# A change to a kernel

A Trainium2 kernel in raw Bass. Each change is traced through the code before it is run; then its result is given, and at the end why.

## The inputs

From the reference program:

~~~python
kernel_name = 'mk_decoder_postln_d1_seqx_r4_f02ba1'
~~~

The reference program's inputs, by name, type and shape:

~~~text
x: float32 [16, 256, 256]
ctx_1024: float32 [16, 256, 256]
itok_BxSx2_0_63: int32 [16, 256, 2]
L0_attn_qkv_weight: float32 [768, 256]
L0_attn_proj_weight: float32 [256, 256]
L0_attn_proj_bias: float32 [256]
L0_xattn_Wq: float32 [256, 256]
L0_xattn_Wk: float32 [256, 256]
L0_xattn_Wv: float32 [256, 256]
L0_xattn_Wo: float32 [256, 256]
L0_xattn_bo: float32 [256]
L0_ffn_U1: float32 [256, 64]
L0_ffn_V1: float32 [64, 1024]
L0_ffn_b1: float32 [1024]
L0_ffn_U2: float32 [1024, 64]
L0_ffn_V2: float32 [64, 256]
L0_ffn_b2: float32 [256]
~~~

## The kernel

This version passes the check below. Parts that the changes do not touch are left out, as marked.

~~~python
from contextlib import ExitStack
import numpy as np
import concourse.bass as bass
from concourse import mybir
F32 = mybir.dt.float32
F32R = mybir.dt.float32r
F16 = mybir.dt.float16
I32 = mybir.dt.int32
U32 = mybir.dt.uint32
ALU = mybir.AluOpType
ACT = mybir.ActivationFunctionType
AX = mybir.AxisListType
P = 128
B, T, C = 16, 256, 256
TT = T // P
CC = C // P
H1, D1 = 32, 8
G1 = P // D1
H2, D2 = 16, 16
HG = 6
NG = -(-H2 // HG)
QR = HG * D2
HEADS = [h for g in range(CC) for h in range(8 * g, 8 * g + HG)] + [h for h in range(H2) if h % 8 >= HG]
NQ = 8
HC = 4
HP = 32
VW = P + G1
R, F = 64, 1024
FB = 512
NFB = B * T // FB
NF = F // P
SCALE = float(D2) ** -0.5
LN_EPS = 1e-5
DEN_EPS = 1e-15
MAX_UNIT = 256.0
MAX_CLAMP = 1.6e7
MAGIC = 1.5 * 2.0 ** 23
TWO_PI = 2 * np.pi
PI_A = 6.28125
PI_B = float(np.float32(np.float32((TWO_PI - PI_A) * 2 ** 20).round() / 2 ** 20))
PI_C = float(np.float32(TWO_PI - PI_A - PI_B))
HALF_PI = float(np.float32(np.pi / 2))
PI_LOW = 3.1415925
def wait(eng, sem, value):
    if not isinstance(value, int) or value > 0:
        eng.wait_ge(sem, value)
def build(nc, a):
    ctx = ExitStack()
    with ctx:
        def sb(name, shape, dt=F32):
            return ctx.enter_context(nc.sbuf_tensor(name, shape, dt))
        def pb(name, shape, dt=F32):
            return ctx.enter_context(nc.psum_tensor(name, shape, dt))
        def sem(name):
            return ctx.enter_context(nc.semaphore(name))
        def parts(name, shape):
            return sb(name + "_h", shape, F32R), sb(name + "_l", shape, F32R)
# ... lines 58 to 73 left out
        vk_mask = sb("vk_mask", [P, CC, VW])
# ... lines 75 to 89 left out
        x_fm = sb("x_fm", [P, 2, CC, T])
        c_fm = sb("c_fm", [P, 2, CC, T])
        x_tm = sb("x_tm", [P, 2, TT, C])
        xs_fm = parts("xs_fm", [P, CC, T])
        cs_fm = parts("cs_fm", [P, CC, T])
        q1_fm = sb("q1_fm", [P, CC, T])
        kv1_tm = sb("kv1_tm", [P, TT, 2 * CC, VW])
        vk_sb = sb("vk_sb", [P, CC, VW])
# ... lines 98 to 147 left out
        SC = [pb(f"SC{i}", [P, HC, T]) for i in range(2)]
        FR = [pb(f"FR{i}", [P, 512]) for i in range(2)]
        BK = [pb(f"BK{i}", [P, 512]) for i in range(2)]
# ... lines 151 to 156 left out
        s_x_fm = [sem(f"s_x_fm{i}") for i in range(2)]
# ... lines 158 to 165 left out
        s_x_hi, s_xs, s_c_hi, s_cs = map(sem, ("s_x_hi", "s_xs", "s_c_hi", "s_cs"))
# ... lines 167 to 169 left out
        s_q1_mm, s_kv1_mm, s_k2_mm, s_v2_mm, s_vk_mm, s_lin_mm = map(
            sem, ("s_q1_mm", "s_kv1_mm", "s_k2_mm", "s_v2_mm", "s_vk_mm", "s_lin_mm"))
        s_lint_mm, s_proj_mm, s_x1t_mm, s_q2_mm = map(sem, ("s_lint_mm", "s_proj_mm", "s_x1t_mm", "s_q2_mm"))
        s_s1_mm, s_shift_mm, s_s2_mm, s_pv_mm = map(sem, ("s_s1_mm", "s_shift_mm", "s_s2_mm", "s_pv_mm"))
        s_ot_mm, s_att_mm, s_wo_mm, s_x2t_mm, s_p_mm = map(
            sem, ("s_ot_mm", "s_att_mm", "s_wo_mm", "s_x2t_mm", "s_p_mm"))
        s_h_mm, s_u2_mm, s_ff_mm = map(sem, ("s_h_mm", "s_u2_mm", "s_ff_mm"))
        s_q1_ev, s_kv1_ev, s_k2_ev, s_v2_ev, s_vk_ev, s_lin_ev = map(
            sem, ("s_q1_ev", "s_kv1_ev", "s_k2_ev", "s_v2_ev", "s_vk_ev", "s_lin_ev"))
        s_lint_ev, s_proj_ev, s_x1t_ev, s_q2_ev = map(sem, ("s_lint_ev", "s_proj_ev", "s_x1t_ev", "s_q2_ev"))
        s_max, s_shift_ev, s_exp, s_pv_ev = map(sem, ("s_max", "s_shift_ev", "s_exp", "s_pv_ev"))
        s_att_ev, s_attt_ev, s_wo_ev, s_x2t_ev, s_p_ev = map(
            sem, ("s_att_ev", "s_attt_ev", "s_wo_ev", "s_x2t_ev", "s_p_ev"))
# ... lines 183 to 187 left out
        s_shift_part, s_shift = sem("s_shift_part"), sem("s_shift")
        s_rden2 = sem("s_rden2")
        s_st1, s_mv1, s_ve1 = sem("s_st1"), sem("s_mv1"), sem("s_ve1")
        s_st2, s_mv2, s_ve2 = sem("s_st2"), sem("s_mv2"), sem("s_ve2")
# ... lines 192 to 195 left out
        def wait_apart(eng, sem, value):
            wait(eng, sem, value)
            eng.sem_inc(s_apart, 1)
        N_W_REST = 9
        N_ONES, N_ZEROS = 3, 7
        N_K_DMA = H2
        LAST = B - 1
        def flat(ap):
            return ap.rearrange("p a b -> p (a b)")
# ... lines 205 to 209 left out
        N_STAGED = [16, 16, 16, 16, 32, 32]
        N_MAIN = 4
        block = ctx.enter_context(nc.Block())
        @block.sync
        def _(sp):
            def load_x(m, par):
                wait(sp, s_xs, m - 1)
                sp.dma_start(x_fm[:, par], a["x_fm"][bass.ds(m, 1)].rearrange("o p c t -> (o p) c t")
                             ).then_inc(s_x_fm[par], 16)
                wait(sp, s_cs, m - 1)
                sp.dma_start(c_fm[:, par], a["c_fm"][bass.ds(m, 1)].rearrange("o p c t -> (o p) c t")
                             ).then_inc(s_c_fm[par], 16)
                wait(sp, s_xb, m - 1)
                sp.dma_start(x_tm[:, par], a["x_tm"][bass.ds(m, 1)].rearrange("o p c t -> (o p) c t")
                             ).then_inc(s_x_tm[par], 16)
            def place_k(n, par):
                wait_apart(sp, s_k_rope, n + 1)
                wait(sp, s_s2_mm, NQ * (n - 1))
                for i, h in enumerate(HEADS):
                    src, dst = D2 * (h % 8), D2 * (i % HG)
                    sp.dma_start(k_blk[par][dst:dst + D2, i, :], k_rope[src:src + D2, par, h // 8, :]
                                 ).then_inc(s_k_placed[par], 16)
            def stage_in(k, dst, name):
                sp.dma_start(dst, a[name]).then_inc(s_stage[k], 16)
            stage_in(0, split[0][0], "w_qkv1")
            load_x(0, 0)
            for c in range(2):
                sp.dma_start(pos[64 * c:64 * c + 64], a["pos"][c].unsqueeze(0).broadcast_to([4, B, T])
                             ).then_inc(s_pos, 16)
            sp.dma_start(vk_mask[:], a["vk_mask"]).then_inc(s_front_const, 16)
            stage_in(1, split[1][0], "w_v2")
            sp.dma_start(ident[:], a["ident"]).then_inc(s_front_const, 16)
# ... lines 242 to 259 left out
            sp.wait_ge(s_tab_out, 16 * 8)
            for i, dst in enumerate((cos_t, sin_t)):
                sp.dma_start(dst[:], a["rope"][i].rearrange("c h f n -> (c h f) n").unsqueeze(0)
                             .broadcast_to([8, D2, B * T])).then_inc(s_tab_in, 16)
            sp.wait_ge(s_zeros, N_ZEROS)
            place_k(0, 0)
            def keep(p, par):
                sp.wait_ge(s_x2b, p + 2)
                sp.dma_start(a["x2"][bass.ds(p, 1)].rearrange("o p t c -> (o p) t c"), x2b[:, par]
                             ).then_inc(s_x2_out, 16)
                wait_apart(sp, s_x2_out, 16 * (p + 1))
            def step(b, par, ahead=True, tail=True):
                if ahead:
                    load_x(b + 2, par)
                place_k(b + 1, 1 - par)
                if tail:
                    keep(b - 1, 1 - par)
            step(0, 0, tail=False)
            with sp.Fori(0, 6) as i:
                step(2 * i + 1, 1)
                step(2 * i + 2, 0)
            step(B - 3, 1)
            step(B - 2, 0, ahead=False)
            keep(LAST - 1, 0)
            keep(LAST, 1)
            def fetch(i, h):
                sp.dma_start(x2_blk[:, h], a["x2"][bass.ds(2 * i + h, 1)].rearrange("o p t c -> (o p) t c")
                             ).then_inc(s_x2_in[h], 16)
            def ffn_block(i, more=True):
                for h in range(2):
                    if more:
                        sp.wait_ge(s_y3, 2 * i + h + 3)
                        fetch(i + 1, h)
                for h in range(2):
                    sp.wait_ge(s_y, 4 * i + 2 * h + 2)
                    sp.dma_start(a["out"][bass.ds(2 * i + h, 1)].rearrange("o p t c -> (o p) t c"),
                                 y_out[:, h]).then_inc(s_out[h], 16)
# ... lines 297 to 302 left out
            for h in range(2):
                sp.wait_ge(s_out[h], 16 * NFB)
        @block.gpsimd
        def _(pool):
            def split_in(m, h, par, src, dst, loaded, used, s_hi, s_lo):
                wait(pool, loaded[par], 16 * (h + 1))
                wait_apart(pool, *used)
                hi, lo, x = flat(dst[0][:]), flat(dst[1][:]), flat(src[:, par])
                pool.tensor_scalar(hi, x, 1.0, 0.0, ALU.mult, ALU.add).then_inc(s_hi, 1)
                pool.wait_ge(s_hi, m + 1)
                pool.tensor_tensor(lo, x, hi.bitcast(F32), ALU.subtract).then_inc(s_lo, 1)
            def split_x(m, h, par):
                split_in(m, h, par, x_fm, xs_fm, s_x_fm, (s_kv1_mm, 2 * m), s_x_hi, s_xs)
            def split_c(m, h, par):
                split_in(m, h, par, c_fm, cs_fm, s_c_fm, (s_v2_mm, m), s_c_hi, s_cs)
            def residual_bias(m, h, par):
                pool.wait_ge(s_x_tm[par], 16 * (h + 1))
                wait(pool, s_proj_ev, m)
                pool.tensor_tensor(xb_tm[:], x_tm[:, par], b_p1[:].unsqueeze(1).broadcast_to([P, TT, C]),
                                   ALU.add).then_inc(s_xb, 1)
            def rope_k(n, h, par):
                cos, sin = (t[:, bass.ds(n * T, T)].unsqueeze(1).broadcast_to([P, CC, T]) for t in (cos_t, sin_t))
                pool.wait_ge(s_k2_ev, n + 1)
                pool.tensor_tensor(k_cos[:], k16[:], cos, ALU.mult).then_inc(s_k_part, 1)
                pool.wait_ge(s_k_rot, n + 1)
                pool.tensor_tensor(k_sin[:], k_rot[:], sin, ALU.mult).then_inc(s_k_part, 1)
                wait(pool, s_k_placed[par], 16 * N_K_DMA * h)
                pool.wait_ge(s_k_part, 2 * n + 2)
                pool.tensor_tensor(k_rope[:, par], k_cos[:], k_sin[:], ALU.add).then_inc(s_k_rope, 1)
            def norm1(n):
                pool.wait_ge(s_ve1, 2 * n + 2)
                pool.tensor_tensor(rs1[:], ve1[:], minus_half[:], ALU.pow).then_inc(s_rs1, 1)
                wait_apart(pool, s_rs1, n + 1)
                for t in range(TT):
                    pool.tensor_scalar(x1_tm[:, t], y1[:, t], nm1[:, t:t + 1], rs1[:, t:t + 1],
                                       ALU.add, ALU.mult).then_inc(s_x1, 1)
            def residual2(n, par):
                pool.wait_ge(s_x1, 2 * n + 2)
                wait(pool, s_wo_ev, n - 1)
                pool.tensor_tensor(x1b[:, par], x1_tm[:], b_o2[:].unsqueeze(1).broadcast_to([P, TT, C]),
                                   ALU.add).then_inc(s_x1b, 1)
            def rstd2(p):
                pool.wait_ge(s_ve2, p + 1)
                pool.tensor_tensor(rs2[:], ve2[:], minus_half[:], ALU.pow).then_inc(s_rs2, 1)
            def keep_x2(p, par):
                pool.wait_ge(s_x2, 2 * p + 2)
                if isinstance(p, int):
                    wait(pool, s_x2_out, 16 * (p - 1))
                pool.tensor_tensor(x2b[:, par], x2_tm[:],
                                   b_ff2[:].unsqueeze(1).broadcast_to([P, TT, C]), ALU.add).then_inc(s_x2b, 1)
            def step(b, h, h_ahead, par, front=True, tail=True, ahead=True):
                if front:
                    rope_k(b + 1, h, 1 - par)
                if ahead:
                    split_x(b + 2, h_ahead, par)
                    split_c(b + 2, h_ahead, par)
                if tail:
                    rstd2(b - 1)
                if front:
                    norm1(b + 1)
                if tail:
                    keep_x2(b - 1, 1 - par)
                if front:
                    residual2(b + 1, 1 - par)
                if ahead:
                    residual_bias(b + 2, h_ahead, par)
            pool.sem_inc(s_x2b, 1)
            pool.memset(minus_half[:], -0.5).then_inc(s_half, 1)
            pool.memset(kv1_tm[:], 1.0).then_inc(s_ones, 1)
            split_x(0, 0, 0)
            split_c(0, 0, 0)
# ... lines 374 to 386 left out
            for k in (4, 5):
                pool.wait_ge(s_w_hi, k + 1)
                src, hi, lo = split[k]
                pool.tensor_tensor(lo, src, hi.bitcast(F32), ALU.subtract).then_inc(s_ff_lo, 1)
            step(0, 0, 1, 0, tail=False)
            with pool.Fori(0, 6) as i:
                step(2 * i + 1, i + 1, i + 1, 1)
                step(2 * i + 2, i + 1, i + 2, 0)
            step(B - 3, (B - 2) // 2, (B - 1) // 2, 1)
            step(B - 2, (B - 1) // 2, None, 0, ahead=False)
            step(LAST, None, None, 1, front=False, ahead=False)
            rstd2(LAST)
            keep_x2(LAST, 1)
            def norm3(i):
                for h in range(2):
                    pool.wait_ge(s_ve3, 4 * i + 2 * h + 2)
                    pool.tensor_tensor(rs3[:, h], ve3[:, h], minus_half[:], ALU.pow).then_inc(s_rs3, 1)
                    wait_apart(pool, s_rs3, 2 * i + h + 1)
                    if not isinstance(i, int) or i > 0:
                        wait_apart(pool, s_out[h], 16 * i)
                    for t in range(TT):
                        pool.tensor_scalar(y_out[:, h, t], y3[:, h, t], nm3[:, h, t:t + 1], rs3[:, h, t:t + 1],
                                           ALU.add, ALU.mult).then_inc(s_y, 1)
# ... lines 410 to 413 left out
        def _(act):
# ... lines 415 to 419 left out
            def weights_hi(k):
                act.wait_ge(s_stage[k], N_STAGED[k])
                src, hi, _ = split[k]
                act.activation(hi, src, ACT.Copy).then_inc(s_w_hi, 1)
            weights_hi(0)
            act.wait_ge(s_ang, 8)
            act.activation(tab[:, 0], red[:, 1], ACT.Sin).then_inc(s_tab, 1)
            act.activation(tab[:, 1], red[:, 0], ACT.Sin).then_inc(s_tab, 1)
            act.activation(tab[:, 2], red[:, 0], ACT.Sin, scale=-1.0).then_inc(s_tab, 1)
            act.preload_act_table(ACT.Exp)
            for k in range(1, N_MAIN):
                weights_hi(k)
            act.wait_ge(s_ones, N_ONES)
            def ev_q1(n):
                act.wait_ge(s_q1_mm, n + 1)
                act.activation(q1_fm[:].rearrange("p c t -> p (c t)"), FR[0][:], ACT.Relu).then_inc(s_q1_ev, 1)
            def ev_kv1(n, t):
                act.wait_ge(s_kv1_mm, 2 * n + t + 1)
                act.activation(kv1_tm[:, t, :, 0:P], FR[1 - t][:].rearrange("p (c e) -> p c e", e=P),
                               ACT.Relu).then_inc(s_kv1_ev, 1)
            def ev_v2(n, par):
                act.wait_ge(s_v2_mm, n + 1)
                act.activation(v_aug[par][:, :, :, 0:D2],
                               BK[0][:].rearrange("p (t h d) -> p t h d", t=TT, h=H2),
                               ACT.Copy).then_inc(s_v2_ev, 1)
            def ev_k2(n):
                act.wait_ge(s_k2_mm, n + 1)
                wait(act, s_k_rope, n)
                act.activation(flat(k16[:]), BK[0][:], ACT.Copy).then_inc(s_k2_ev, 1)
            def ev_q2(n):
                act.wait_ge(s_q2_mm, n + 1)
                wait(act, s_q_rope, n)
                act.activation(flat(q16[:]), FR[1][:], ACT.Copy).then_inc(s_q2_ev, 1)
            def ev_pv(b):
                act.wait_ge(s_pv_mm, NQ * (b + 1))
                act.activation(o_fm[:, 2:4].rearrange("p q t -> p (q t)"), BK[1][:], ACT.Copy).then_inc(s_pv_ev, 1)
            def ev_lint(n):
                act.wait_ge(s_lint_mm, n + 1)
                act.activation(lin_fm[:].rearrange("p c t -> p (c t)"), FR[0][:], ACT.Copy).then_inc(s_lint_ev, 1)
            def ev_att(p):
                act.wait_ge(s_att_mm, p + 1)
                act.activation(att_fm[:].rearrange("p c t -> p (c t)"), BK[0][:], ACT.Copy).then_inc(s_attt_ev, 1)
            def ev_x1(n):
                act.wait_ge(s_x1t_mm, n + 1)
                act.activation(flat(x1_fm[0][:]), FR[0][:], ACT.Copy).then_inc(s_x1_hi, 1)
            def ev_x2t(p):
                act.wait_ge(s_x2t_mm, p + 1)
                act.activation(x2_fm[:].rearrange("p c t -> p (c t)"), FR[0][:], ACT.Copy).then_inc(s_x2t_ev, 1)
            def ev_p(p):
                act.wait_ge(s_p_mm, p + 1)
                act.activation(p_hi[R:P], FR[1][R:P, 0:T], ACT.Copy).then_inc(s_p_hi, 1)
                act.activation(p_fm[0:R, bass.ds(p * T, T)], FR[1][0:R, 0:T], ACT.Copy).then_inc(s_p_hi, 1)
            def exp_chunk(b, j):
                act.wait_ge(s_s2_mm, NQ * b + j + 1)
                wait(act, s_pv_mm, NQ * b + j - 3)
                act.activation(probs[:, j % 4], SC[j % 2][:], ACT.Exp, scale=SCALE).then_inc(s_exp, 1)
            def step(b, par, front=True, tail=True):
                if front:
                    ev_k2(b + 1)
                    ev_q1(b + 1)
                    ev_kv1(b + 1, 0)
                    ev_kv1(b + 1, 1)
                if tail:
                    ev_att(b - 1)
                if front:
                    ev_v2(b + 1, 1 - par)
                    ev_lint(b + 1)
                for j in range(NQ):
                    exp_chunk(b, j)
                    if j == 5 and front:
                        ev_x1(b + 1)
                    if j == 6:
                        if front:
                            ev_q2(b + 1)
                        if tail:
                            ev_x2t(b - 1)
                if tail:
                    ev_p(b - 1)
                ev_pv(b)
            act.sem_inc(s_x2t_ev, 1)
            ev_q1(0)
            ev_kv1(0, 0)
            ev_kv1(0, 1)
            ev_k2(0)
            ev_v2(0, 0)
            ev_lint(0)
            ev_x1(0)
            ev_q2(0)
            for k in range(N_MAIN, len(split)):
                weights_hi(k)
            act.wait_ge(s_tab_out, 16 * 8)
            act.wait_ge(s_w_lo, N_MAIN)
            act.wait_ge(s_ff_lo, 2)
            step(0, 0, tail=False)
            with act.Fori(0, 7) as i:
                step(2 * i + 1, 1)
                step(2 * i + 2, 0)
            step(LAST, 1, front=False)
            ev_att(LAST)
            ev_x2t(LAST)
            ev_p(LAST)
            act.sem_inc(s_gelu, 4)
            def gelu(i, f):
                wait(act, s_u2_mm, NF * i + f + 1)
                act.wait_ge(s_h_mm, NF * i + f + 1)
                act.activation(gel[:, f % 4], SC[f % 4 // 2][:].rearrange("p h t -> p (h t)")[
                    :, FB * (f % 2):FB * (f % 2) + FB], ACT.Gelu_apprx_tanh,
                    bias=b_ff1[:, f:f + 1]).then_inc(s_gelu, 1)
            def ev_qf(i):
                act.wait_ge(s_u2_mm, NF * i + NF + 4)
                act.activation(qf_fm[0][:], BK[0][:], ACT.Copy).then_inc(s_qf_hi, 1)
            for f in range(NF):
                gelu(0, f)
# ... lines 533 to 539 left out
        def _(dve):
# ... lines 541 to 544 left out
            dve.wait_ge(s_ang, 2)
            for k, quarter in enumerate((0.0, 0.25)):
                dve.tensor_scalar(turns[:, k], ang[:], 1.0 / TWO_PI, quarter, ALU.mult, ALU.add)
            dve.memset(nmax[:], 0.0).then_inc(s_ang, 1)
# ... lines 549 to 562 left out
            def weights_lo(k):
                dve.wait_ge(s_w_hi, k + 1)
                src, hi, lo = split[k]
                dve.tensor_tensor(lo, src, hi.bitcast(F32), ALU.subtract).then_inc(s_w_lo, 1)
            for k in range(N_MAIN):
                weights_lo(k)
            dve.memset(shift16[:].bitcast(F32), 0.0).then_inc(s_zeros, 1)
            for i in range(2):
                dve.memset(q_grp[i][:].bitcast(F32), 0.0).then_inc(s_zeros, 1)
                dve.tensor_copy(k_blk[i][QR:P], shift_rows[QR:P].unsqueeze(2).broadcast_to([P - QR, H2, T])
                                ).then_inc(s_zeros, 1)
            dve.wait_ge(s_front_const, 32)
            dve.wait_ge(s_zeros, N_ZEROS)
            def vk(n):
                dve.wait_ge(s_vk_mm, n + 1)
                dve.tensor_tensor(vk_sb[:], FR[0][:, 0:CC * VW].rearrange("p (c e) -> p c e", c=CC), vk_mask[:],
                                  ALU.mult).then_inc(s_vk_ev, 1)
            def lin(n):
                den = [FR[t][:, 0:CC * VW].rearrange("p (c e) -> p c e", c=CC) for t in range(TT)]
                for t in range(TT):
                    dve.wait_ge(s_lin_mm, 2 * n + t + 1)
                    dve.tensor_scalar(den1[:, t], den[t][:, :, P:VW], DEN_EPS, None, ALU.add).then_inc(s_lin_den, 1)
                dve.wait_ge(s_lin_den, 3 * n + 2)
                dve.reciprocal(rden1[:], den1[:]).then_inc(s_lin_den, 1)
                dve.wait_ge(s_lin_den, 3 * n + 3)
                for t in range(TT):
                    for c in range(CC):
                        ins = dve.tensor_tensor(
                            lin_tm[:, t, c * P:(c + 1) * P].rearrange("p (h e) -> p h e", h=G1),
                            den[t][:, c, 0:P].rearrange("p (h e) -> p h e", h=G1),
                            rden1[:, t, c].unsqueeze(2).broadcast_to([P, G1, D1]), ALU.mult)
                    ins.then_inc(s_lin_ev, 1)
            def turn_halves(dst, src, s_rot):
                dve.stream_shuffle(dst[:].bitcast(U32), src[:].bitcast(U32), [i ^ (D2 // 4) for i in range(32)]
                                   ).then_inc(s_rot, 1)
            def k_halves(n):
                wait_apart(dve, s_k2_ev, n + 1)
                turn_halves(k_rot, k16, s_k_rot)
            def rope_q(n, par):
# ... lines 602 to 606 left out
                dve.tensor_tensor(q_sin[:], rot[:], sin, ALU.mult).then_inc(s_q_part, 1)
                wait(dve, s_s2_mm, NQ * (n - 1))
                dve.wait_ge(s_q_part, 2 * n + 2)
                dve.tensor_tensor(q_grp[par][0:QR, 0:CC], q_cos[0:QR], q_sin[0:QR], ALU.add)
# ... lines 611 to 614 left out
            def add1(n):
                dve.wait_ge(s_proj_mm, n + 1)
                dve.wait_ge(s_xb, n + 1)
                wait(dve, s_x1, 2 * n)
                dve.tensor_tensor(y1[:], FR[1][:].rearrange("p (t c) -> p t c", t=TT), xb_tm[:], ALU.add
                                  ).then_inc(s_proj_ev, 1)
            def stats(y, ready, st, s_st, mv, s_mv, base):
                dve.wait_ge(*ready)
                for t in range(TT):
                    dve.bn_stats(st[:, t], y[:, t]).then_inc(s_st, 1)
                for t in range(TT):
                    wait_apart(dve, s_st, base + t + 1)
                    dve.bn_aggr(mv[:, t], st[:, t]).then_inc(s_mv, 1)
                dve.wait_ge(s_mv, base + TT)
            def stats1(n):
                stats(y1, (s_proj_ev, n + 1), st1, s_st1, mv1, s_mv1, 2 * n)
                dve.tensor_scalar(ve1[:], mv1[:, :, 1], LN_EPS, None, ALU.add).then_inc(s_ve1, 1)
                dve.tensor_scalar(nm1[:], mv1[:, :, 0], -1.0, None, ALU.mult).then_inc(s_ve1, 1)
            def ev_x1(n):
                dve.wait_ge(s_x1_hi, n + 1)
                dve.tensor_tensor(flat(x1_fm[1][:]), FR[0][:], flat(x1_fm[0][:]).bitcast(F32), ALU.subtract
                                  ).then_inc(s_x1t_ev, 1)
            def ev_p(p):
                dve.wait_ge(s_p_hi, 2 * p + 2)
                dve.tensor_tensor(p_fm[R:P, bass.ds(p * T, T)], FR[1][R:P, 0:T], p_hi[R:P].bitcast(F32),
                                  ALU.subtract).then_inc(s_p_ev, 1)
            def row_max(b, c):
                t, q = c // HC, c % HC
                dve.wait_ge(s_s1_mm, NQ * b + c + 1)
                dve.tensor_reduce(nmax[:, t, HC * q:HC * q + HC], SC[c % 2][:], AX.X, ALU.max, negate=True
                                  ).then_inc(s_max, 1)
            def shift(b):
                dve.wait_ge(s_max, NQ * b + NQ)
                dve.tensor_scalar(nmax_c[:], nmax[:], MAX_CLAMP, -MAX_CLAMP, ALU.min, ALU.max).then_inc(s_shift_part, 1)
                dve.wait_ge(s_shift_part, 2 * b + 1)
                src = nmax_c[:].rearrange("p t (g h) -> p (t g) h", g=NG)
                out = shift16[:].rearrange("p t g r -> p (t g) r")
                dve.tensor_scalar(out[:, :, 0:HG], src, 1.0 / MAX_UNIT, None, ALU.mult).then_inc(s_shift_part, 1)
                dve.wait_ge(s_shift_part, 2 * b + 2)
                dve.scalar_tensor_tensor(out[:, :, HG:2 * HG], out[:, :, 0:HG], -MAX_UNIT, src,
                                         ALU.mult, ALU.add).then_inc(s_shift, 1)
            def ev_shift(b, par):
                dve.wait_ge(s_shift_mm, b + 1)
                dve.tensor_copy(q_grp[par][QR:P].rearrange("p g t -> p (g t)"), SC[0][:, 0:2].rearrange("p h t -> p (h t)").bitcast(F16)[
                    QR:P, 0:NG * T]
                                ).then_inc(s_shift_ev, 1)
            def ev_pv(b):
                dve.wait_ge(s_pv_mm, NQ * b + NQ // 2)
                dve.tensor_copy(o_fm[:, 0:2].rearrange("p q t -> p (q t)"), BK[0][:]).then_inc(s_pv_ev, 1)
            def att_norm(p):
                o = [BK[t][:].rearrange("p (h r) -> p h r", r=HP) for t in range(TT)]
                for t in range(TT):
                    dve.wait_ge(s_ot_mm, 2 * p + t + 1)
                    dve.reciprocal(rden2[:, t], o[t][:, :, D2]).then_inc(s_rden2, 1)
                for t in range(TT):
                    dve.wait_ge(s_rden2, 2 * p + t + 1)
                    dve.tensor_tensor(att_tm[:, t].rearrange("p (h d) -> p h d", h=H2), o[t][:, :, 0:D2],
                                      rden2[:, t].unsqueeze(2).broadcast_to([P, H2, D2]), ALU.mult
                                      ).then_inc(s_att_ev, 1)
            def add2(p, par):
                dve.wait_ge(s_wo_mm, p + 1)
                dve.wait_ge(s_x1b, p + 1)
                dve.tensor_tensor(y2[:], BK[1][:].rearrange("p (t c) -> p t c", t=TT), x1b[:, par], ALU.add
                                  ).then_inc(s_wo_ev, 1)
            def stats2(p):
                stats(y2, (s_wo_ev, p + 1), st2, s_st2, mv2, s_mv2, 2 * p)
                dve.tensor_scalar(ve2[:], mv2[:, :, 1], LN_EPS, None, ALU.add).then_inc(s_ve2, 1)
            def norm2(p):
                dve.wait_ge(s_rs2, p + 1)
                dve.wait_ge(s_x2b, p + 1)
                for t in range(TT):
                    dve.tensor_scalar(x2_tm[:, t], y2[:, t], mv2[:, t, 0:1], rs2[:, t:t + 1],
                                      ALU.subtract, ALU.mult).then_inc(s_x2, 1)
            def step(b, par, front=True, tail=True):
                for c in range(NQ):
                    row_max(b, c)
                    if c == 2 and front:
                        k_halves(b + 1)
                    if c == 3 and tail:
                        att_norm(b - 1)
                    if c == 6 and front:
                        vk(b + 1)
                shift(b)
                if front:
                    lin(b + 1)
                ev_shift(b, par)
                if tail:
                    add2(b - 1, 1 - par)
                    stats2(b - 1)
                if front:
                    add1(b + 1)
                    stats1(b + 1)
                if tail:
                    norm2(b - 1)
                ev_pv(b)
                if front:
                    ev_x1(b + 1)
                    rope_q(b + 1, 1 - par)
                if tail:
                    ev_p(b - 1)
            vk(0)
            lin(0)
            k_halves(0)
            add1(0)
            stats1(0)
# ... lines 720 to 723 left out
            dve.wait_ge(s_ff_lo, 2)
            step(0, 0, tail=False)
            with dve.Fori(0, 7) as i:
                step(2 * i + 1, 1)
                step(2 * i + 2, 0)
            step(LAST, 1, front=False)
            att_norm(LAST)
            add2(LAST, 1)
            stats2(LAST)
            norm2(LAST)
            ev_p(LAST)
            dve.sem_inc(s_qf_ev, 1)
            dve.sem_inc(s_y3, 2)
            def ffn_block(i):
                dve.wait_ge(s_qf_hi, i + 1)
                dve.tensor_tensor(qf_fm[1][:], BK[0][:], qf_fm[0][:].bitcast(F32), ALU.subtract
                                  ).then_inc(s_qf_ev, 1)
                for h in range(2):
                    dve.wait_ge(s_ff_mm, 2 * i + h + 1)
                    dve.wait_ge(s_x2_in[h], 16 * (i + 1))
                    if not isinstance(i, int) or i > 0:
                        dve.wait_ge(s_y, 4 * i - 2 + 2 * h)
                    dve.tensor_tensor(y3[:, h], FR[h][:].rearrange("p (t c) -> p t c", t=TT), x2_blk[:, h], ALU.add
                                      ).then_inc(s_y3, 1)
                for h in range(2):
# ... lines 749 to 755 left out
        def _(pe):
            def product(out, lhs, rhs):
                for c in range(CC):
                    for k, (i, j) in enumerate(((0, 0), (0, 1), (1, 0))):
                        mm = pe.matmul(out, lhs(i, c), rhs(j, c), start=(c + k == 0), stop=(c + k == CC + 1))
                return mm
            def feature_major(out, w, col, x):
                for o in range(CC):
                    mm = product(out[:, o * T:(o + 1) * T],
                                 lambda i, c: w[i][:, c, col + o * P:col + (o + 1) * P], lambda i, c: x[i][:, c])
                return mm
            def q1(n):
                pe.wait_ge(s_xs, n + 1)
                wait(pe, s_x1t_ev, n)
                wait(pe, s_x2t_ev, n - 1)
                feature_major(FR[0], w_qkv1, 0, xs_fm).then_inc(s_q1_mm, 1)
            def kv1(n, t):
                if t == 0:
                    wait(pe, s_q2_ev, n)
                    wait(pe, s_p_ev, n - 1)
                else:
                    pe.wait_ge(s_q1_ev, n + 1)
                product(FR[1 - t][:], lambda i, c: xs_fm[i][:, c, t * P:(t + 1) * P],
                        lambda i, c: w_qkv1[i][:, c, C:3 * C]).then_inc(s_kv1_mm, 1)
            def v2(n, tail):
                if tail:
                    pe.wait_ge(s_attt_ev, n - 1)
                else:
                    pe.wait_ge(s_k2_ev, n + 1)
                for t in range(TT):
                    mm = product(BK[0][:, t * C:(t + 1) * C], lambda i, c: cs_fm[i][:, c, t * P:(t + 1) * P],
                                 lambda i, c: w_v2[i][:, c])
                mm.then_inc(s_v2_mm, 1)
            def k2(n):
                pe.wait_ge(s_cs, n + 1)
                if isinstance(n, int) and n == 1:
                    pe.wait_ge(s_v2_ev, n)
                else:
                    wait(pe, s_pv_ev, 2 * (n - 1))
                feature_major(BK[0], w_k2, 0, cs_fm).then_inc(s_k2_mm, 1)
            def vk(n):
                pe.wait_ge(s_kv1_ev, 2 * n + 2)
                for c in range(CC):
                    for t in range(TT):
                        mm = pe.matmul(FR[0][:, c * VW:(c + 1) * VW], kv1_tm[:, t, c, 0:P], kv1_tm[:, t, CC + c],
                                       start=(t == 0), stop=(t == TT - 1))
                mm.then_inc(s_vk_mm, 1)
            def lin(n, t):
                if t == 0:
                    pe.wait_ge(s_vk_ev, n + 1)
                for c in range(CC):
                    mm = pe.matmul(FR[t][:, c * VW:(c + 1) * VW], q1_fm[:, c, t * P:(t + 1) * P], vk_sb[:, c],
                                   start=True, stop=True)
                mm.then_inc(s_lin_mm, 1)
            def turn(dst, src, done):
                for c in range(CC):
                    for t in range(TT):
                        mm = pe.transpose(dst[:, c * T + t * P:c * T + (t + 1) * P], src[:, t, c * P:(c + 1) * P],
                                          ident[:])
                mm.then_inc(done, 1)
            def project(dst, src, w, t):
                for c in range(CC):
                    mm = pe.matmul(dst[:, t * C:(t + 1) * C], src[:, c, t * P:(t + 1) * P], w[:, c],
                                   start=(c == 0), stop=(c == CC - 1))
                return mm
            def lin_t(n):
                pe.wait_ge(s_lin_ev, 2 * n + 2)
                turn(FR[0], lin_tm, s_lint_mm)
            def proj1(n, t):
                if t == 0:
                    pe.wait_ge(s_lint_ev, n + 1)
                mm = project(FR[1], lin_fm, w_p1, t)
                if t == TT - 1:
                    mm.then_inc(s_proj_mm, 1)
            def x1_t(n):
                pe.wait_ge(s_x1, 2 * n + 2)
                turn(FR[0], x1_tm, s_x1t_mm)
            def q2(n):
                pe.wait_ge(s_x1t_ev, n + 1)
                pe.wait_ge(s_proj_ev, n + 1)
                feature_major(FR[1], w_q2, 0, x1_fm).then_inc(s_q2_mm, 1)
            def scores1(b, c, h, par):
                t, q = c // HC, c % HC
                if c == 0:
                    pe.wait_ge(s_k_placed[par], 16 * N_K_DMA * (h + 1))
                    pe.wait_ge(s_q_rope, b + 1)
                if c < 2:
                    wait(pe, s_exp, NQ * b - 1 + c)
                else:
                    pe.wait_ge(s_max, NQ * b + c - 1)
                for k in range(0, HC, 2):
                    hd = HC * q + k
                    mm = pe.matmul(SC[c % 2][:, k:k + 2].rearrange("p h t -> p (h t)"),
                                   q_grp[par][0:QR, hd // HG, t * P:(t + 1) * P],
                                   k_blk[par][0:QR, hd:hd + 2].rearrange("p h t -> p (h t)"),
                                   start=True, stop=True)
                mm.then_inc(s_s1_mm, 1)
            def shift_t(b):
                pe.wait_ge(s_shift, b + 1)
                out = SC[0][:, 0:2].rearrange("p h t -> p (h t)").bitcast(F16)
                for g in range(NG):
                    for t in range(TT):
                        mm = pe.transpose(out[QR:P, g * T + t * P:g * T + (t + 1) * P], shift16[:, t, g], ident16[:])
                mm.then_inc(s_shift_mm, 1)
            def scores2(b, j, par):
                q, t = j // 2, j % 2
                if j == 0:
                    pe.wait_ge(s_shift_ev, b + 1)
                if j < 2:
                    pe.wait_ge(s_max, NQ * b + NQ - 1 + j)
                else:
                    pe.wait_ge(s_exp, NQ * b + j - 1)
                for k in range(HC):
                    hd = HC * q + k
                    mm = pe.matmul(SC[j % 2][:, k], k_blk[par][:, hd, t * P:(t + 1) * P], q_grp[par][:, hd // HG],
                                   start=True, stop=True)
                mm.then_inc(s_s2_mm, 1)
            def pv(b, j, par, front):
                q, t = j // 2, j % 2
                pe.wait_ge(s_exp, NQ * b + j + 1)
                if j == 0:
                    if front:
                        pe.wait_ge(s_v2_ev, b + 2)
                    else:
                        pe.wait_ge(s_v2_ev, b + 1)
                        pe.wait_ge(s_attt_ev, b)
                if j == 4:
                    wait(pe, s_wo_ev, b)
                for k in range(HC):
                    mm = pe.matmul(BK[q // 2][HP * k:HP * (k + 1), (q % 2) * T:(q % 2 + 1) * T],
                                   v_aug[par][:, t, HC * q + k], probs[:, j % 4, k],
                                   start=(t == 0), stop=(t == TT - 1))
                mm.then_inc(s_pv_mm, 1)
            def o_t(p, t, front=False):
                pe.wait_ge(s_pv_ev, 2 * p + 2)
                if front and t == 0:
                    pe.wait_ge(s_k2_ev, p + 3)
                for q in range(H2 // HC):
                    mm = pe.transpose(BK[t][:, q * P:(q + 1) * P], o_fm[:, q, t * P:(t + 1) * P], ident[:])
                mm.then_inc(s_ot_mm, 1)
            def att_t(p):
                pe.wait_ge(s_att_ev, 2 * p + 2)
                turn(BK[0], att_tm, s_att_mm)
            def wo(p, t):
                if t == 0:
                    pe.wait_ge(s_attt_ev, p + 1)
                mm = project(BK[1], att_fm, w_o2, t)
                if t == TT - 1:
                    mm.then_inc(s_wo_mm, 1)
            def x2_t(p, front):
                pe.wait_ge(s_x2, 2 * p + 2)
                if front:
                    pe.wait_ge(s_x1t_ev, p + 3)
                else:
                    pe.wait_ge(s_x1t_ev, B)
                    pe.wait_ge(s_x2t_ev, p + 1)
                turn(FR[0], x2_tm, s_x2t_mm)
            def p_ff(p, front):
                pe.wait_ge(s_x2t_ev, p + 2)
                if front:
                    pe.wait_ge(s_q2_ev, p + 3)
                else:
                    pe.wait_ge(s_q2_ev, B)
                    pe.wait_ge(s_p_ev, p + 1)
                for c in range(CC):
                    for k in range(2):
                        mm = pe.matmul(FR[1][R * k:R * k + R, 0:T], w_u1[:, c], x2_fm[:, c],
                                       start=(c == 0), stop=(c == CC - 1))
                mm.then_inc(s_p_mm, 1)
            def step(b, h, par, front=True, tail=True):
                n, p = b + 1, b - 1
                scores1(b, 0, h, par)
                scores1(b, 1, h, par)
                if front:
                    k2(n)
                scores1(b, 2, h, par)
                if front:
                    q1(n)
                scores1(b, 3, h, par)
                if tail:
                    o_t(p, 0, front)
                    o_t(p, 1)
                scores1(b, 4, h, par)
                if front:
                    kv1(n, 0)
                scores1(b, 5, h, par)
                if front:
                    kv1(n, 1)
                scores1(b, 6, h, par)
                if front:
                    vk(n)
                scores1(b, 7, h, par)
                if tail:
                    att_t(p)
                if front:
                    lin(n, 0)
                    lin(n, 1)
                    v2(n, tail)
                shift_t(b)
                if tail:
                    wo(p, 0)
                    wo(p, 1)
                if front:
                    lin_t(n)
                scores2(b, 0, par)
                scores2(b, 1, par)
                if front:
                    proj1(n, 0)
                    proj1(n, 1)
                for j in range(2, NQ):
                    if j == 7:
                        if front:
                            q2(n)
                        if tail:
                            x2_t(p, front)
                    scores2(b, j, par)
                    pv(b, j - 2, par, front)
                    if j == 5 and front:
                        x1_t(n)
                if tail:
                    p_ff(p, front)
                pv(b, NQ - 2, par, front)
                pv(b, NQ - 1, par, front)
            pe.wait_ge(s_w_lo, 1)
            q1(0)
            kv1(0, 0)
            kv1(0, 1)
            pe.wait_ge(s_w_lo, N_MAIN)
            k2(0)
            vk(0)
            lin(0, 0)
            lin(0, 1)
            v2(0, False)
            pe.wait_ge(s_front_const, 32)
            lin_t(0)
            pe.wait_ge(s_w_rest, 16 * N_W_REST)
            for t in range(TT):
                proj1(0, t)
            x1_t(0)
            q2(0)
            step(0, 0, 0, tail=False)
            with pe.Fori(0, 7) as i:
                step(2 * i + 1, i, 1)
                step(2 * i + 2, i + 1, 0)
            step(LAST, LAST // 2, 1, front=False)
            o_t(LAST, 0)
            o_t(LAST, 1)
            att_t(LAST)
            wo(LAST, 0)
            wo(LAST, 1)
            x2_t(LAST, False)
            p_ff(LAST, False)
            pe.sem_inc(s_u2_mm, 4)
            pe.wait_ge(s_ff_lo, 2)
            pe.wait_ge(s_p_ev, B + 1)
            def h_ff(i, f):
                wait_apart(pe, s_gelu, NF * i + f + 1)
                out = SC[f % 4 // 2][:].rearrange("p h t -> p (h t)")[:, FB * (f % 2):FB * (f % 2) + FB]
                for k in range(2):
                    mm = pe.matmul(out, w_v1[k][:, f * P:(f + 1) * P], p_fm[:, bass.ds(i * FB, FB)],
                                   start=(k == 0), stop=(k == 1))
                mm.then_inc(s_h_mm, 1)
            def u2_ff(i, f):
                for k in range(2):
                    pe.wait_ge(s_gelu, NF * i + f + k + 5)
                    if f + k == 0:
                        pe.wait_ge(s_qf_ev, i + 1)
                    pe.matmul(BK[0][R * k:R * k + R, :], w_u2[:, f + k], gel[:, (f + k) % 4],
                              start=(f == 0), stop=(f == NF - 2)).then_inc(s_u2_mm, 1)
            def v2_ff(i):
                pe.wait_ge(s_qf_ev, i + 2)
                for h in range(2):
                    pe.wait_ge(s_y3, 2 * i + h + 1)
                    for t in range(TT):
                        tok = slice((2 * h + t) * P, (2 * h + t + 1) * P)
                        for k, (a_, b_) in enumerate(((0, 0), (0, 1), (1, 0))):
                            mm = pe.matmul(FR[h][:, t * C:(t + 1) * C], qf_fm[a_][:, tok], w_d2[b_][:],
                                           start=(k == 0), stop=(k == 2))
                    mm.then_inc(s_ff_mm, 1)
            def ffn_block(i, first=False):
                for f in range(0, NF, 2):
                    h_ff(i, f)
                    h_ff(i, f + 1)
                    if f == 2 and not first:
                        v2_ff(i - 1)
                    if f >= 2:
                        u2_ff(i, f - 2)
                u2_ff(i, NF - 2)
# ... lines 1044 to 1047 left out
def kernel(**inputs):
    import concourse.bacc as bacc
    from concourse.bass_utils import run_bass_kernel_spmd
    def chunks(w):
        return np.ascontiguousarray(w.reshape(-1, P, w.shape[1]).transpose(1, 0, 2))
    get = {k: np.asarray(v) for k, v in inputs.items()}
    x, c = get["x"], get["ctx_1024"]
    rows, heads = np.arange(P), np.arange(G1)
    vk_mask = np.concatenate([rows[:, None] // D1 == rows[None] // D1, rows[:, None] // D1 == heads[None]], 1)
    shift_rows = np.zeros((P - QR, H2), np.float16)
    for h in range(H2):
# ... lines 1059 to 1062 left out
    arrays = {
        "x_fm": x.reshape(B, T, CC, P).transpose(0, 3, 2, 1),
        "c_fm": c.reshape(B, T, CC, P).transpose(0, 3, 2, 1),
        "x_tm": x.reshape(B, TT, P, C).transpose(0, 2, 1, 3),
# ... lines 1067 to 1082 left out
        "ident16": np.eye(P, dtype=np.float16),
        "vk_mask": np.repeat(vk_mask[:, None].astype(np.float32), CC, 1),
        "shift_rows": shift_rows,
        "freq": np.tile(np.repeat(inv_freq, B), 2).reshape(P, 1).astype(np.float32),
# ... lines 1087 to 1089 left out
    aps = {k: nc.dram_tensor(f"in_{k}", v.shape, mybir.dt.from_np(v.dtype), kind="ExternalInput").ap()
           for k, v in arrays.items()}
    aps["rope"] = nc.dram_tensor("rope_tables", (2, 2, 2, 4, B * T), F16, kind="Internal").ap()
    aps["x2"] = nc.dram_tensor("x2_kept", (B, P, TT, C), F32, kind="Internal").ap()
    aps["out"] = nc.dram_tensor("out_0", (B, P, TT, C), F32, kind="ExternalOutput").ap()
# ... lines 1095 to 1099 left out
~~~

## The check

Each version is built for the chip and then run in the instruction-level simulator with its race detector on. The run must end, and the outputs must be finite and agree with the reference within bounds. A version can fail by a data race, a semaphore race, a deadlock, NaN or inf, wrong values, a read of memory that it has not written, or a refusal by the build. The simulator fills memory that was never written with NaN and refuses most reads of bytes that still belong to an earlier tile. The race detector takes semaphore waits and drains, with what follows from them, as order. Queue order serves between TensorE's matmuls and transposes, except in the row-tile case below; on another engine it does not order a compute instruction's write after an earlier compute instruction's read, whatever the distance. It also counts as data races, when nothing orders them, two engines on one PSUM bank and 32-partition quadrant, reads included; two matmuls from different row tiles of one tiling mode into one bank and quadrant; and two Pool instructions in which different Q7 cores both read or both write the same 16 partitions, the cores being counted from each operand's start partition. A wait on an engine's compute instruction covers its earlier compute instructions. Most reads of SBUF or PSUM bytes last written under another tensor's name are refused, padding included.

## Change 1, to the kernel above

~~~diff
--- before.py
+++ after.py
@@ -312,7 +312,7 @@
                 pool.wait_ge(s_hi, m + 1)
                 pool.tensor_tensor(lo, x, hi.bitcast(F32), ALU.subtract).then_inc(s_lo, 1)
             def split_x(m, h, par):
-                split_in(m, h, par, x_fm, xs_fm, s_x_fm, (s_kv1_mm, 2 * m), s_x_hi, s_xs)
+                split_in(m, h, par, x_fm, xs_fm, s_x_fm, (s_q1_mm, m), s_x_hi, s_xs)
             def split_c(m, h, par):
                 split_in(m, h, par, c_fm, cs_fm, s_c_fm, (s_v2_mm, m), s_c_hi, s_cs)
             def residual_bias(m, h, par):
@@ -435,7 +435,7 @@
                 act.activation(q1_fm[:].rearrange("p c t -> p (c t)"), FR[0][:], ACT.Relu).then_inc(s_q1_ev, 1)
             def ev_kv1(n, t):
                 act.wait_ge(s_kv1_mm, 2 * n + t + 1)
-                act.activation(kv1_tm[:, t, :, 0:P], FR[1 - t][:].rearrange("p (c e) -> p c e", e=P),
+                act.activation(kv1_tm[:, t, :, 0:P], (FR[1], BK[1])[t][:].rearrange("p (c e) -> p c e", e=P),
                                ACT.Relu).then_inc(s_kv1_ev, 1)
             def ev_v2(n, par):
                 act.wait_ge(s_v2_mm, n + 1)
@@ -476,9 +476,9 @@
             def step(b, par, front=True, tail=True):
                 if front:
                     ev_k2(b + 1)
-                    ev_q1(b + 1)
                     ev_kv1(b + 1, 0)
                     ev_kv1(b + 1, 1)
+                    ev_q1(b + 1)
                 if tail:
                     ev_att(b - 1)
                 if front:
@@ -488,18 +488,16 @@
                     exp_chunk(b, j)
                     if j == 5 and front:
                         ev_x1(b + 1)
-                    if j == 6:
-                        if front:
-                            ev_q2(b + 1)
-                        if tail:
-                            ev_x2t(b - 1)
-                if tail:
+                if front:
+                    ev_q2(b + 1)
+                if tail:
+                    ev_x2t(b - 1)
                     ev_p(b - 1)
                 ev_pv(b)
             act.sem_inc(s_x2t_ev, 1)
-            ev_q1(0)
             ev_kv1(0, 0)
             ev_kv1(0, 1)
+            ev_q1(0)
             ev_k2(0)
             ev_v2(0, 0)
             ev_lint(0)
@@ -575,7 +573,7 @@
             dve.wait_ge(s_zeros, N_ZEROS)
             def vk(n):
                 dve.wait_ge(s_vk_mm, n + 1)
-                dve.tensor_tensor(vk_sb[:], FR[0][:, 0:CC * VW].rearrange("p (c e) -> p c e", c=CC), vk_mask[:],
+                dve.tensor_tensor(vk_sb[:], FR[1][:, 0:CC * VW].rearrange("p (c e) -> p c e", c=CC), vk_mask[:],
                                   ALU.mult).then_inc(s_vk_ev, 1)
             def lin(n):
                 den = [FR[t][:, 0:CC * VW].rearrange("p (c e) -> p c e", c=CC) for t in range(TT)]
@@ -663,11 +661,11 @@
                 dve.tensor_copy(o_fm[:, 0:2].rearrange("p q t -> p (q t)"), BK[0][:]).then_inc(s_pv_ev, 1)
             def att_norm(p):
                 o = [BK[t][:].rearrange("p (h r) -> p h r", r=HP) for t in range(TT)]
-                for t in range(TT):
-                    dve.wait_ge(s_ot_mm, 2 * p + t + 1)
+                for k, t in enumerate((1, 0)):
+                    dve.wait_ge(s_ot_mm, 2 * p + k + 1)
                     dve.reciprocal(rden2[:, t], o[t][:, :, D2]).then_inc(s_rden2, 1)
-                for t in range(TT):
-                    dve.wait_ge(s_rden2, 2 * p + t + 1)
+                for k, t in enumerate((1, 0)):
+                    dve.wait_ge(s_rden2, 2 * p + k + 1)
                     dve.tensor_tensor(att_tm[:, t].rearrange("p (h d) -> p h d", h=H2), o[t][:, :, 0:D2],
                                       rden2[:, t].unsqueeze(2).broadcast_to([P, H2, D2]), ALU.mult
                                       ).then_inc(s_att_ev, 1)
@@ -688,10 +686,11 @@
             def step(b, par, front=True, tail=True):
                 for c in range(NQ):
                     row_max(b, c)
-                    if c == 2 and front:
-                        k_halves(b + 1)
-                    if c == 3 and tail:
-                        att_norm(b - 1)
+                    if c == 2:
+                        if tail:
+                            att_norm(b - 1)
+                        if front:
+                            k_halves(b + 1)
                     if c == 6 and front:
                         vk(b + 1)
                 shift(b)
@@ -765,17 +764,17 @@
                                  lambda i, c: w[i][:, c, col + o * P:col + (o + 1) * P], lambda i, c: x[i][:, c])
                 return mm
             def q1(n):
-                pe.wait_ge(s_xs, n + 1)
                 wait(pe, s_x1t_ev, n)
                 wait(pe, s_x2t_ev, n - 1)
                 feature_major(FR[0], w_qkv1, 0, xs_fm).then_inc(s_q1_mm, 1)
             def kv1(n, t):
                 if t == 0:
+                    pe.wait_ge(s_xs, n + 1)
                     wait(pe, s_q2_ev, n)
                     wait(pe, s_p_ev, n - 1)
                 else:
-                    pe.wait_ge(s_q1_ev, n + 1)
-                product(FR[1 - t][:], lambda i, c: xs_fm[i][:, c, t * P:(t + 1) * P],
+                    wait(pe, s_att_ev, 2 * (n - 1))
+                product((FR[1], BK[1])[t][:], lambda i, c: xs_fm[i][:, c, t * P:(t + 1) * P],
                         lambda i, c: w_qkv1[i][:, c, C:3 * C]).then_inc(s_kv1_mm, 1)
             def v2(n, tail):
                 if tail:
@@ -797,11 +796,12 @@
                 pe.wait_ge(s_kv1_ev, 2 * n + 2)
                 for c in range(CC):
                     for t in range(TT):
-                        mm = pe.matmul(FR[0][:, c * VW:(c + 1) * VW], kv1_tm[:, t, c, 0:P], kv1_tm[:, t, CC + c],
+                        mm = pe.matmul(FR[1][:, c * VW:(c + 1) * VW], kv1_tm[:, t, c, 0:P], kv1_tm[:, t, CC + c],
                                        start=(t == 0), stop=(t == TT - 1))
                 mm.then_inc(s_vk_mm, 1)
             def lin(n, t):
                 if t == 0:
+                    pe.wait_ge(s_q1_ev, n + 1)
                     pe.wait_ge(s_vk_ev, n + 1)
                 for c in range(CC):
                     mm = pe.matmul(FR[t][:, c * VW:(c + 1) * VW], q1_fm[:, c, t * P:(t + 1) * P], vk_sb[:, c],
@@ -929,18 +929,18 @@
                 if front:
                     k2(n)
                 scores1(b, 2, h, par)
+                if tail:
+                    o_t(p, 1)
+                    o_t(p, 0, front)
+                scores1(b, 3, h, par)
+                if front:
+                    kv1(n, 0)
+                scores1(b, 4, h, par)
+                if front:
+                    kv1(n, 1)
+                scores1(b, 5, h, par)
                 if front:
                     q1(n)
-                scores1(b, 3, h, par)
-                if tail:
-                    o_t(p, 0, front)
-                    o_t(p, 1)
-                scores1(b, 4, h, par)
-                if front:
-                    kv1(n, 0)
-                scores1(b, 5, h, par)
-                if front:
-                    kv1(n, 1)
                 scores1(b, 6, h, par)
                 if front:
                     vk(n)
@@ -954,32 +954,31 @@
                 shift_t(b)
                 if tail:
                     wo(p, 0)
+                if front:
+                    lin_t(n)
+                if tail:
                     wo(p, 1)
-                if front:
-                    lin_t(n)
                 scores2(b, 0, par)
-                scores2(b, 1, par)
                 if front:
                     proj1(n, 0)
                     proj1(n, 1)
+                scores2(b, 1, par)
                 for j in range(2, NQ):
-                    if j == 7:
-                        if front:
-                            q2(n)
-                        if tail:
-                            x2_t(p, front)
                     scores2(b, j, par)
                     pv(b, j - 2, par, front)
                     if j == 5 and front:
                         x1_t(n)
-                if tail:
+                if front:
+                    q2(n)
+                if tail:
+                    x2_t(p, front)
                     p_ff(p, front)
                 pv(b, NQ - 2, par, front)
                 pv(b, NQ - 1, par, front)
             pe.wait_ge(s_w_lo, 1)
-            q1(0)
             kv1(0, 0)
             kv1(0, 1)
+            q1(0)
             pe.wait_ge(s_w_lo, N_MAIN)
             k2(0)
             vk(0)
@@ -998,8 +997,8 @@
                 step(2 * i + 1, i, 1)
                 step(2 * i + 2, i + 1, 0)
             step(LAST, LAST // 2, 1, front=False)
+            o_t(LAST, 1)
             o_t(LAST, 0)
-            o_t(LAST, 1)
             att_t(LAST)
             wo(LAST, 0)
             wo(LAST, 1)
~~~

### Trace

1. The diff, hunk by hunk.
   - Pool `split_x`: the reuse guard of `xs_fm` goes from `(s_kv1_mm, 2 * m)` to `(s_q1_mm, m)`.
   - ACT `ev_kv1`: t=1 reads BK[1], t=0 reads FR[1].
   - ACT step and prologue: `ev_q1` after both `ev_kv1`; `ev_q2`, `ev_x2t` after all eight exps.
   - DVE `vk`: reads FR[1].
   - `att_norm`: t order (1, 0), counts by k.
   - DVE step: `att_norm`, then `k_halves`, both at c=2.
   - PE `q1`: no `s_xs` wait. `kv1`: t=0 gains it; t=1 writes BK[1] behind `s_att_ev >= 2(n-1)`.
   - PE `vk`: writes FR[1]. `lin` gains `s_q1_ev >= n+1`.
   - PE step, prologue and tail: new order of `o_t`, `kv1`, `q1`, `wo`/`lin_t`, `proj1`, `q2`, `x2_t`.

2. `xs_fm` is single. Does `s_q1_mm >= m` cover all readers of batch m-1? PE now issues `kv1(m-1,0)`, `kv1(m-1,1)`, `q1(m-1)`. The Trainium skill's TensorE page says matmuls complete in program order, so the q1 count covers both kv1 products. m=0 waits for nothing; m=1 needs 1, from the prologue; m=8 needs 8; m=15 needs 15, from q1(14) in step 13. The new guard is later on the same queue than the old one.

3. `q1` loses `pe.wait_ge(s_xs, n + 1)`. `kv1(n,0)` now has that wait and precedes `q1(n)` on PE in the prologue and in `step`. The weights are behind `s_w_lo >= 1`, still ahead of all three. Closed.

4. Could Pool's stronger guard close a cycle? In step b Pool runs `rope_k(b+1)`, then waits for `q1(b+1)`. PE reaches that after `kv1(n,1)`, which needs `att_norm(b-1)`, and `scores1(5)`, which needs `s_max` 8b+4. DVE reaches both with no Pool work beyond earlier steps: `k_halves` needs only `s_k2_ev`, and ACT `ev_k2(n)` needs `s_k_rope >= n`, from Pool's previous step. `q1(n)` needs `s_x1t_ev` n and `s_x2t_ev` n-1, both from step b-1 (the initial increment gives b after `ev_x2t(b-2)`). No cycle.

5. BK[1] has a new tenant. Before `kv1(n,1)` in step b come `pv(b-1)`, then `o_t(b-1,1)`.
   - `o_t(p,1)` waits `s_pv_ev >= 2p+2`: both evacuations of step p are complete. For b=1 this is 2.
   - `att_norm(p)` reads BK[1] and BK[0], then raises `s_att_ev` to 2p+2 = 2b. `kv1(n,1)` waits 2(n-1) = 2b: b=1 gives 2, b=8 gives 16, b=14 gives 28. Both final increments must have happened, and DVE's earlier reciprocals are covered by a wait on its later instructions.
   - b=0: the value is 0, no wait. BK[1] last held `kv1(0,1)`, and PE waited `s_kv1_ev >= 2` at `vk(0)`.
   - n=0: the value is -2, skipped; the bank is fresh.

6. After `kv1(n,1)`, does the next BK[1] writer collide with ACT's read? `vk(n)` waits `s_kv1_ev >= 2n+2`, so both reads are finished before `wo(p,0)`, or in step 0 before `pv(0,4)`. Closed by that line.

7. FR[1] sequence: `kv1(n,0)` after `s_q2_ev >= n` and `s_p_ev >= n-1`; `vk(n)` after `s_kv1_ev`; DVE reads it after `s_vk_mm >= n+1`; `lin(n,1)` writes after `s_vk_ev >= n+1`; `proj1` follows `s_lint_ev`, itself behind `lin_t`, which waits `s_lin_ev >= 2n+2`. Each reader is matched. The vk width is 2*144 = 288 fp32, inside the 512 of a bank, and its two groups run one after the other, so no start clears an open sum.

8. FR[0] sequence: `q1(n)`, ACT `ev_q1`, `lin(n,0)`. The old `kv1(n,1)` wait on `s_q1_ev` is gone; is FR[0] protected? `lin` t=0 now has `pe.wait_ge(s_q1_ev, n + 1)`, which also orders `q1_fm` before its read. ACT's rewrite of `q1_fm` follows `s_q1_mm`, later than `lin(n-1)` on PE. `lin_t` waits for DVE. `x1_t` needs `s_x1 >= 2n+2`, downstream of `proj1` and so of `ev_lint`. Closed.

9. `o_t` and `att_norm` order. First `o_t(p,1)` brings `s_ot_mm` to 2p+1, then `o_t(p,0)` to 2p+2. DVE for k=0, t=1 waits 2p+1 and reads BK[1]; for k=1, t=0 it waits 2p+2 and reads BK[0]. `s_rden2` counts follow the same order. p=0: 1, 2; p=14: 29, 30; p=15: 31, 32, with the tail order changed too. BK[0] is behind `s_k2_ev >= p+3`, which is n+1, in the t=0 call. For p=15 front is False and no k2 is present.

10. DVE waits in `att_norm` before `row_max(3)`: PE needs only `scores1(2)` (`s_max` 8b+1), `k2` and its ACT evacuation to issue both transposes. DVE has already done `row_max` 0 to 2. No hang. The rewrite of `att_tm` and `rden2` follows `add2(p-1)`'s `s_wo_mm` wait, behind `att_t(p-1)`.

11. ACT against PE early in the step: ACT takes k2, kv1(0), kv1(1), q1, att, v2, lint; PE issues k2, kv1(0), kv1(1), q1, att_t, v2, lin_t. The orders agree. `proj1` before `scores2(1)` waits `ev_lint`, which precedes any exp. `wo(p,1)` after `lin_t` waits on DVE `lin`, issued before `ev_shift` and `add2`. Different banks separate the transposes from the `wo` groups.

12. End of step: PE runs `scores2(7)`, `pv(5)`, `q2`, `x2_t`, `p_ff`, `pv(6)`, `pv(7)`. Exp 7 needs `s_s2_mm` 8b+8 and `s_pv_mm` 8b+4, both before q2. `q2` needs `s_x1t_ev >= n+1`: ACT `ev_x1` after exp 5, DVE after `ev_pv` at `s_pv_mm` 8b+4. `x2_t` has its own `s_x1t_ev >= p+3` for FR[0]. `p_ff` needs `s_x2t_ev >= p+2` and `s_q2_ev >= p+3`, both ACT work after exp 7. ACT `ev_q2` needs `s_q_rope >= n`, from the previous step. ACT `ev_p` then `ev_pv` match the order. In step 15, q2 is absent and `s_q2_ev >= B` is already met. Part of `rope_q` is left out; the hunks leave it alone.

13. Remaining reuse: `kv1_tm` is rewritten after `s_kv1_mm(n)`, behind `vk(n-1)` on PE; `vk_sb` after `s_vk_mm(n)`, behind `lin(n-1)`. `x2_tm`, read by the later `x2_t(p)`, is rewritten after `s_wo_mm` of the next step. `x2_fm` is rewritten only after `s_x2t_mm`, behind `p_ff(p-1)`.

14. Weighing: no fault remains. The riskiest new access is `kv1(n,1)` writing BK[1], where DVE has just read; `wait(pe, s_att_ev, 2 * (n - 1))` closes it, and `vk`'s `s_kv1_ev` wait closes the far side. The residual doubt is a cross-engine cycle or an omitted prologue line. The forecast is a pass.

Verdict before the run: it passes the check (chance of passing: 90 in 100).

### Result

The version passed the check.

## Why change 1 passed

A near version failed with a data race:

~~~text
RaceCondition: Single-core race (core 0)
WRITE(xs_fm_h) without proper synchronization with prior op READ(xs_fm_h) which is PE instruction #21, but this WRITE is only synchronized with PE instructions through #12.
Prior Instruction I-1769 :  PE Matmult out=[dt.float32@FR0_set+256:[[512, 128], [1, 256]]] in=[dt.float32r@xs_fm_h_set:[[512, 128], [1, 256]], dt.float32r@w_qkv1_l_set+128:[[1536, 128], [1, 128]]] start_tensor_calc=False stop_tensor_calc=False tile_size=(128, 128) tile_position=(0, 0) 
[cut]
~~~

From that version to this one:

~~~diff
--- before.py
+++ after.py
@@ -313,5 +313,5 @@
                 pool.tensor_tensor(lo, x, hi.bitcast(F32), ALU.subtract).then_inc(s_lo, 1)
             def split_x(m, h, par):
-                split_in(m, h, par, x_fm, xs_fm, s_x_fm, (s_kv1_mm, 2 * m), s_x_hi, s_xs)
+                split_in(m, h, par, x_fm, xs_fm, s_x_fm, (s_q1_mm, m), s_x_hi, s_xs)
             def split_c(m, h, par):
                 split_in(m, h, par, c_fm, cs_fm, s_c_fm, (s_v2_mm, m), s_c_hi, s_cs)
~~~

`xs_fm` has one buffer, and Pool rewrites it for batch m while PE may still be reading batch m-1. The change moves `q1` behind both `kv1` products, so `q1` becomes the last reader. The guard `(s_q1_mm, m)` follows that move. The Trainium skill's TensorE page says matmuls complete in program order, so `s_q1_mm >= m` also covers both `kv1` products.

The near version kept `(s_kv1_mm, 2 * m)`. For m=1 that waits for 2, which the prologue's `kv1(0, 0)` and `kv1(0, 1)` reach before `q1(0)`. Each product issues 6 matmuls, so the wait covers 12, and the message says "through #12". `q1(0)` then takes 13 to 24. Its second output half, c=0, third product is the 21st. That matches "PE instruction #21", the output at `FR0_set+256`, and the operands `xs_fm_h` and `w_qkv1_l_set+128`. The WRITE is likely the `hi` write of `split_x` for batch 1; the message does not name that instruction.

In the kernel before the change, `q1` preceded `kv1`, so the `kv1` count covered it. The deciding rule, that a write must wait for the last reader, comes from the code order and the message.

On a chip. No chip run of this version is shown, and a pass in the simulator leaves that open.

The trace in hindsight. The forecast was right. Step 2 decided it: it names the new PE order and shows that the `q1` count covers both `kv1` products, with waits 1 for m=1 and 15 for m=15, which recount correctly. Step 4 shows that the later guard closes no cycle. Step 14 ranks `kv1(n,1)` into BK[1] as the riskiest access, while the near run broke at `xs_fm`; step 2 had already closed that place. The pass settles, for the simulator, the doubt about a cross-engine cycle or an omitted prologue line. Step 12 touched the partly omitted `rope_q` without resting the verdict on it.

To carry over. When PE work that reads a single buffer is reordered, find the new last reader and check that the overwriting engine's wait covers that reader, with the count recomputed for the first reuse.
